# A change to a kernel

A Trainium2 kernel in raw Bass. Each change is traced through the code before it is run; then its result is given, and at the end why.

## The inputs

The reference program's inputs, by name, type and shape:

~~~text
x: float32 [16, 128, 256]
ctx_512: float32 [16, 128, 64]
L0_attn_Wk: float32 [256, 256]
L0_attn_bk: float32 [256]
L0_attn_Wv: float32 [256, 256]
L0_attn_bv: float32 [256]
L0_attn_Wr: float32 [256, 256]
L0_attn_br: float32 [256]
L0_attn_Wo: float32 [256, 256]
L0_attn_bo: float32 [256]
L0_attn_tmk: float32 [1, 1, 256]
L0_attn_tmv: float32 [1, 1, 256]
L0_attn_tmr: float32 [1, 1, 256]
L0_attn_time_decay: float32 [256]
L0_attn_time_first: float32 [256]
L0_ffn_rn_pre1: float32 [256]
L0_ffn_rn_pre2: float32 [256]
L0_ffn_rn_post1: float32 [256]
L0_ffn_rn_post2: float32 [256]
L0_ffn_rn_post: float32 [256]
L0_ffn_w_gate: float32 [256, 1024]
L0_ffn_w_up: float32 [256, 1024]
L0_ffn_w_down: float32 [1024, 256]
L0_ffn_router_w: float32 [256, 8]
L0_ffn_router_scale: float32 [256]
L0_ffn_per_expert_scale: float32 [8]
L0_ffn_we_gate: float32 [8, 256, 128]
L0_ffn_we_up: float32 [8, 256, 128]
L0_ffn_we_down: float32 [8, 128, 256]
L1_attn_Wq: float32 [2048, 256]
L1_attn_Wk: float32 [512, 256]
L1_attn_Wv: float32 [512, 256]
L1_attn_Wo: float32 [256, 2048]
L1_attn_qn_w: float32 [128]
L1_attn_kn_w: float32 [128]
L1_xattn_Wq: float32 [256, 256]
L1_xattn_Wkv_expand: float32 [512, 64]
L1_xattn_Wout: float32 [256, 256]
L1_ffn_w_gate: float32 [1024, 256]
L1_ffn_w_up: float32 [1024, 256]
L1_ffn_w_down: float32 [256, 1024]
~~~

## The kernel

This version passes the check below. Parts that the changes do not touch are left out, as marked.

~~~python
from contextlib import ExitStack
import numpy as np
import concourse.bass as bass
from concourse import mybir
ALU = mybir.AluOpType
ACT = mybir.ActivationFunctionType
AX = mybir.AxisListType
F32 = mybir.dt.float32
BF16 = mybir.dt.bfloat16
F32R = mybir.dt.float32r
P = 128
NB = 16
D = 256
KC = D // P
GB = 4
NG = NB // GB
BANK = 512
# ... lines 18 to 23 stand in the diff
CTX = KV_HEADS * HD
HIDDEN = 1024
HC = HIDDEN // P
EXPERTS, TOP = 8, 2
HEADS, KVH, DH = 16, 4, 128
WINDOW, THETA = 64, 10000.0
XHEADS, XHD = 16, 16
FVEC = ["L0_attn_bk", "L0_attn_bv", "L0_attn_br", "L0_attn_tmk", "L0_attn_tmv", "L0_attn_tmr",
        "L0_attn_time_decay", "L0_attn_time_first", "L0_ffn_rn_pre1", "L0_ffn_rn_pre2",
        "L0_ffn_router_scale"]
BK, BV, BR, TMK, TMV, TMR, DECAY, FIRST, PRE1, PRE2, RSCALE = (2 * i for i in range(len(FVEC)))
# ... lines 35 to 42 left out
CONST = {}
# ... lines 44 to 48 left out
CONST_N = _at
class Net:
    pass
def need(engine, sem, count):
    if not isinstance(count, int) or count > 0:
        engine.wait_ge(sem, count)
class Own:
    def __init__(self, engine, sem):
        self.engine, self.sem, self.n = engine, sem, 0
    def did(self, instruction):
        instruction.then_inc(self.sem, 1)
        self.n += 1
        return self.n
    def wait(self, n=None):
        self.engine.wait_ge(self.sem, self.n if n is None else n)
    def again(self):
        self.wait()
        self.engine.sem_clear(self.sem)
        self.n = 0
def wide(column, shape):
    return column.unsqueeze(len(shape) - 1).broadcast_to(shape)
def in_place(nc, name, place, shape):
    return nc.alloc_sbuf_tensor_at(name, shape, F32R, offset=place)
def rounds(engine, one):
    one(0, True, False)
    with engine.Fori(1, NG - 1) as g:
        one(g, False, False)
# ... lines 76 to 96 stand in the diff
        nc.sync.dma_start(tile[:], source).then_inc(net.in_late, 16)
def aggregate(dve, net, done):
    for b in range(NB):
        dve.bn_aggr(net.mean_var[:, b, :], net.stats[:, b, :]).then_inc(done, 1)
def inverse_root(pool, own, out, value, scratch, scale, eps, half):
    own.wait(own.did(pool.tensor_scalar(scratch, value, scale, eps, ALU.mult, ALU.add)))
    return pool.tensor_tensor(out, scratch, half, ALU.pow)
def scale_of(pool, own, net, scratch, aggregated, ready, first, end):
    of = slice(first, end)
    pool.wait_ge(aggregated, end)
    inverse_root(pool, own, net.rstd[:, of], net.mean_var[:, of, 1], scratch[:, of], 1.0, LN_EPS,
                 net.half[:, of]).then_inc(ready, 1)
def layer_norm_scale(pool, own, net, scratch, aggregated, ready, head):
    for first, end in ((0, head), (head, NB)):
        scale_of(pool, own, net, scratch, aggregated, ready, first, end)
def rwkv(nc, net, sem):
# ... lines 113 to 230 stand in the diff
                                       start=(c == 0), stop=(c == KC - 1))
# ... lines 232 to 346 stand in the diff
                    dve.wait_ge(out_ready, 2 * g + j // 2 + 1)
                    b = GB * g + j
                    dve.tensor_tensor(net.x[:, b, :], net.x[:, b, :], ps[:, j // 2, (j % 2) * D:(j % 2) * D + D],
                                      ALU.add).then_inc(added, 1)
# ... lines 351 to 358 stand in the diff
                    own.did(dve.bn_stats(net.stats[:, b, :], net.x[:, b, :]))
# ... lines 360 to 393 stand in the diff
        self.units, self.lag, self.at = units, lag, at
    def unit(self, t, u):
        last = isinstance(t, int) and t == NB - 1
        return (self.units + 1) * t + u + 1 + (u + self.lag > self.at and not last)
    def head(self, t):
        if isinstance(t, int) and t == 0:
            return 0
        return (self.units + 1) * t - self.units + self.at - self.lag + 1
    def unit_bank(self, t, s, u):
        return self.unit(t if isinstance(t, int) else s + 2, u) % 2
    def head_bank(self, t, s):
        return self.head(t if isinstance(t, int) else s + 2) % 2
def pairs(engine, one, steps=NB):
# ... lines 407 to 415 left out
def gqa(nc, net, sem):
    U, RINGS, PTS = KV_HEADS, 4, 8
    VW = 32
    SCALE = float(HD) ** -0.5
    LAG = 3
    PARTS = 4
# ... lines 422 to 427 left out
    def bank(number, t, *at):
        return TR + number(t if isinstance(t, int) else 2, *at) % 2
    with ExitStack() as ctx:
        def sb(name, shape, dt=F32):
            return ctx.enter_context(nc.sbuf_tensor(name, shape, dt))
        h_tok, h_parts = sb("gq_h_tok", [P, 2, D]), sb("gq_h_parts", [P, U * 4, PARTS, HD], F32R)
# ... lines 434 to 441 left out
        scratch = sb("gq_scratch", [P, NB])
        ps = ctx.enter_context(nc.psum_tensor("gq_psum", [P, 8, BANK], F32))
        TR, O = 4, 6
        aggregated = sem("gq_aggregated")
        rstd_ready = sem("gq_rstd")
# ... lines 447 to 453 left out
        normed = sem("gq_normed")
        turned = sem("gq_turned")
        taken = sem("gq_taken")
# ... lines 457 to 465 left out
        added = sem("gq_added")
# ... lines 467 to 471 left out
        def _(sp):
            def fetch(t):
                sp.dma_start(keys[:], net.dram["ctx_keys"][t]).then_inc(keys_in, 16)
            def one(t, s, first, last):
                sp.wait_ge(keys_split, t + 1)
                if not last:
                    fetch(t + 1)
                if isinstance(t, int) and t < 2:
                    sp.wait_ge(zeroed, t + 1)
                need(sp, scored, U * (t - 1))
                for j in range(4):
# ... lines 483 to 490 stand in the diff
            odd = net.const[:, CONST["odd"]].broadcast_to([P, U * P])
            ones = wide(net.ones[:, 0:U * 4], [P, U * 4, 2 * HD]).rearrange("p u (a d) -> p u a d", d=HD)
            def split_keys(t, s):
                pool.wait_ge(keys_in, 16 * (t + 1))
                if not (isinstance(t, int) and t == 0):
                    pool.wait_ge(keys_set[1 - s], set_by(t - 1, 1 - s))
                own.wait(own.did(pool.tensor_tensor(key_parts[:], keys[:], odd, ALU.mult)))
                pool.tensor_tensor(key_parts[:], keys[:], key_parts[:].bitcast(F32),
                                   ALU.subtract).then_inc(keys_split, 1)
            def split_h(t, s):
                h = h_tok[:, s].rearrange("p (u d) -> p u d", d=HD).unsqueeze(2).broadcast_to([P, U * 4, 2, HD])
                pool.wait_ge(normed, t + 1)
                if not (isinstance(t, int) and t == 0):
                    pool.wait_ge(turned, half(t - 1, 1) + 1)
                own.wait(own.did(pool.tensor_tensor(h_parts[:, :, 0:2, :], h, ones, ALU.mult)))
                pool.tensor_tensor(h_parts[:, :, 2:4, :], h, h_parts[:, :, 0:2, :].bitcast(F32),
                                   ALU.subtract).then_inc(h_split, 1)
            def add(t):
                pool.wait_ge(out_read, 2 * t + 2)
                pool.tensor_tensor(net.x[:, t, :], net.x[:, t, :], out.rearrange("p c g j d -> p (c g j d)"),
                                   ALU.add).then_inc(added, 1)
# ... lines 512 to 598 left out
        def _(act):
# ... lines 600 to 604 left out
            def weigh(t, u):
                act.wait_ge(shifted, U * t + u + 1)
                act.activation(weights[:, u % RINGS], weights[:, u % RINGS], ACT.Exp,
                               scale=SCALE).then_inc(weighed, 1)
            def take(t, s, u):
                act.wait_ge(turned, unit(t, u) + 1)
                need(act, attended, 2 * (t - 1) + u // 4 + 1)
                act.activation(weights_t[:, u % PTS], ps[:, bank(unit, t, u), :],
                               ACT.Copy).then_inc(taken, 1)
# ... lines 614 to 634 left out
        def _(dve):
            def normalise(t, s):
                need(dve, h_split, t - 1)
                dve.tensor_scalar(h_tok[:, s, :], net.x[:, t, :], net.mean_var[:, t, 0:1],
                                  net.rstd[:, bass.ds(t, 1)], ALU.subtract, ALU.mult).then_inc(normed, 1)
            def rows(u):
# ... lines 641 to 645 left out
            def shift(t, s, u):
# ... lines 647 to 657 left out
            def divide(t, c):
                dve.wait_ge(inverted, 2 * t + c + 1)
                need(dve, added, t)
                dve.tensor_tensor(out[:, c], heads(c)[:, :, :, 0:HD], wide(rsum[:, c], [P, 4, 4, HD]),
                                  ALU.mult).then_inc(out_read, 1)
# ... lines 663 to 701 left out
def experts(nc, net, sem):
    STEPS = HC + EXPERTS
    with ExitStack() as ctx:
        def sb(name, shape, dt=F32):
            return ctx.enter_context(nc.sbuf_tensor(name, shape, dt))
        h_tok, h_t = sb("ex_h_tok", [P, GB, D]), sb("ex_h_t", [P, KC, GB * P])
        h_high, h_low = sb("ex_h_high", [P, KC, GB * P], F32R), sb("ex_h_low", [P, KC, GB * P], F32R)
# ... lines 709 to 712 left out
        w_high = {n: sb(f"ex_{n}_high", w.shape, F32R) for n, w in raw.items()}
        w_low = {n: in_place(nc, f"ex_{n}_low", net.places[n], w.shape) for n, w in raw.items()}
        dense, mixture = sb("ex_dense", [P, GB, D]), sb("ex_mixture", [P, GB, D])
        junk = sb("ex_junk", [P, D])
        squares, norm = sb("ex_squares", [P, 3, GB]), sb("ex_norm", [P, 3, GB])
        scratch, scratch2 = sb("ex_scratch", [P, NB]), sb("ex_scratch2", [P, NB])
# ... lines 719 to 723 left out
        ps = ctx.enter_context(nc.psum_tensor("ex_psum", [P, 8, BANK], F32))
        ROUTER = 6
        aggregated = sem("ex_aggregated")
        rstd_ready = sem("ex_rstd")
        normed = sem("ex_normed")
        turned = sem("ex_turned")
        taken = sem("ex_taken")
        h_split = sem("ex_h_split")
        w_rounded = sem("ex_w_rounded")
        w_split = sem("ex_w_split")
# ... lines 734 to 763 left out
            def link(instruction):
                own.wait(own.did(instruction))
# ... lines 766 to 774 left out
            def normalise(g, n):
                pool.wait_ge(squared, 3 * GB * g + GB * (n + 1))
                link(pool.tensor_tensor(scratch3[:], squares[:, n], eps[:], ALU.add))
                pool.tensor_tensor(norm[:, n], scratch3[:], net.half[:, 0:GB], ALU.pow).then_inc(norm_ready, 1)
                own.again()
# ... lines 780 to 860 left out
            def take(g):
                act.wait_ge(turned, g + 1)
                need(act, up_full, STEPS * g)
                for c in range(KC):
                    act.activation(h_t[:, c, :], ps[:, c, :], ACT.Copy).then_inc(taken, 1)
                for c in range(KC):
                    act.activation(h_high[:, c, :], ps[:, c, :], ACT.Copy).then_inc(h_split, 1)
# ... lines 868 to 915 left out
            def link(instruction):
                own.wait(own.did(instruction))
            def normalise(g):
                need(dve, turned, g)
                for j in range(GB):
                    b = GB * g + j
                    h = dve.tensor_scalar(h_tok[:, j, :], net.x[:, b, :], net.mean_var[:, b, 0:1],
                                          net.rstd[:, bass.ds(b, 1)], ALU.subtract, ALU.mult)
                h.then_inc(normed, 1)
# ... lines 925 to 1046 left out
def windowed(nc, net, sem):
# ... lines 1048 to 1052 left out
    PJ, SC, TR, AV, OUT = 0, 2, 4, 6, 7
# ... lines 1054 to 1062 left out
    with ExitStack() as ctx:
        def sb(name, shape, dt=F32):
            return ctx.enter_context(nc.sbuf_tensor(name, shape, dt))
        h_tok, h_high = sb("wi_h_tok", [P, 2, D]), sb("wi_h_high", [P, 2, KC, P], F32R)
        h_low = sb("wi_h_low", [P, 2, KC, P], F32R)
# ... lines 1068 to 1074 left out
        w_high = {n: sb(f"wi_w{n}_high", w.shape, F32R) for n, w in raw_w.items()}
        w_low = {n: in_place(nc, f"wi_w{n}_low", net.places[f"w{n}"], w.shape) for n, w in raw_w.items()}
        tables = {n: sb(f"wi_{n}", [P, DH]) for n in ("cos_q", "sin_q", "cos_k", "sin_k")}
        sums, scale = sb("wi_sums", [P, 3, 4]), sb("wi_scale", [P, 5, 4])
        top, bias = sb("wi_top", [P, 2, 4]), sb("wi_bias", [P, 2, 4])
        total, inverse = sb("wi_total", [P, 2, 4]), sb("wi_inverse", [P, 2, 4])
        scratch, scratch2 = sb("wi_scratch", [P, NB]), sb("wi_scratch2", [P, 4])
        eps = sb("wi_eps", [P, 4])
        mask, ident_b = sb("wi_mask", [P, 4, P], BF16), sb("wi_ident", [P, P], BF16)
        ps = ctx.enter_context(nc.psum_tensor("wi_psum", [P, 8, BANK], F32))
        aggregated = sem("wi_aggregated")
        rstd_ready = sem("wi_rstd")
        tables_ready = sem("wi_tables")
        w_rounded = sem("wi_w_rounded")
# ... lines 1089 to 1091 left out
        normed = sem("wi_normed")
        projected = sem("wi_projected")
# ... lines 1094 to 1099 left out
        turned = sem("wi_turned")
# ... lines 1101 to 1110 left out
        output = sem("wi_output")
        added = sem("wi_added")
# ... lines 1113 to 1140 left out
            def link(instruction):
                own.wait(own.did(instruction))
# ... lines 1143 to 1165 left out
            def normalise(t, g):
                pool.wait_ge(inverted, U * t + g + 1)
                pool.tensor_tensor(weights[:, g % 2], weights[:, g % 2], wide(inverse[:, g % 2], [P, 4, P]),
                                   ALU.mult).then_inc(normalised, 1)
# ... lines 1170 to 1393 left out
            def link(instruction):
                own.wait(own.did(instruction))
            def normalise(t, s):
                if not (isinstance(t, int) and t < 2):
                    dve.wait_ge(turned, number("h", t - 2) + 1)
                dve.tensor_scalar(h_tok[:, s, :], net.x[:, t, :], net.mean_var[:, t, 0:1],
                                  net.rstd[:, bass.ds(t, 1)], ALU.subtract, ALU.mult).then_inc(normed, 1)
# ... lines 1401 to 1520 left out
def cross(nc, net, sem):
    U, VW = 4, 32
    SCALE = float(XHD) ** -0.5
    ORDER = [("p", 0), ("p", 1), ("p", 2), ("p", 3), ("h", 0), ("o", 0)]
    TR, AV, PJ = 4, 6, 7
# ... lines 1526 to 1533 left out
    with ExitStack() as ctx:
        def sb(name, shape, dt=F32):
            return ctx.enter_context(nc.sbuf_tensor(name, shape, dt))
        h_tok, h_t = sb("cr_h_tok", [P, 2, D]), sb("cr_h_t", [P, KC, P])
# ... lines 1538 to 1544 left out
        scratch = sb("cr_scratch", [P, NB])
        mask, ident_b = sb("cr_mask", [P, 4, P], BF16), sb("cr_ident", [P, P], BF16)
        ps = ctx.enter_context(nc.psum_tensor("cr_psum", [P, 8, BANK], F32))
        aggregated = sem("cr_aggregated")
        rstd_ready = sem("cr_rstd")
# ... lines 1550 to 1552 left out
        normed = sem("cr_normed")
        turned = sem("cr_turned")
        taken = sem("cr_taken")
        projected = sem("cr_projected")
# ... lines 1557 to 1564 left out
        out_ready = sem("cr_out_ready")
# ... lines 1566 to 1568 left out
        added = sem("cr_added")
# ... lines 1570 to 1573 left out
            def one(t, s, first, last):
                need(sp, projected, 2 * (t - 1))
                sp.dma_start(context[:, s], net.dram["ctx_t"][t]).then_inc(context_in[s], 16)
# ... lines 1577 to 1744 left out
            def weigh(t, s, u):
                act.wait_ge(shifted, U * t + u + 1)
                act.activation(weights[:, s, u], weights[:, s, u], ACT.Exp, scale=SCALE).then_inc(weighed, 1)
# ... lines 1748 to 1788 left out
        def _(dve):
            own = Own(dve, own_dve)
            def link(instruction):
                own.wait(own.did(instruction))
            def normalise(t, s):
                if begun(t, 2):
                    dve.wait_ge(turned, number("h", t - 2) + 1)
                dve.tensor_scalar(h_tok[:, s, :], net.x[:, t, :], net.mean_var[:, t, 0:1],
                                  net.rstd[:, bass.ds(t, 1)], ALU.subtract, ALU.mult).then_inc(normed, 1)
            def shift(t, s, u):
                dve.wait_ge(scored, U * t + u + 1)
                rows = ps[:, u, :].rearrange("p (j t) -> p j t", t=P)
# ... lines 1801 to 1805 left out
            def divide(t):
# ... lines 1807 to 1841 left out
def silu_ffn(nc, net, sem):
    with ExitStack() as ctx:
        def sb(name, shape, dt=F32):
            return ctx.enter_context(nc.sbuf_tensor(name, shape, dt))
        h_tok = sb("ff_h_tok", [P, GB, D])
        h_high, h_low = sb("ff_h_high", [P, KC, GB * P], F32R), sb("ff_h_low", [P, KC, GB * P], F32R)
        gated = sb("ff_gated", [P, 2, BANK])
        high, low = sb("ff_hidden_high", [P, 2, BANK], F32R), sb("ff_hidden_low", [P, 2, BANK], F32R)
        scratch = sb("ff_scratch", [P, NB])
        ps = ctx.enter_context(nc.psum_tensor("ff_psum", [P, 8, BANK], F32))
        DOWN, TURN = 4, 6
        aggregated = sem("ff_aggregated")
        rstd_ready = sem("ff_rstd")
        normed = sem("ff_normed")
        turned = sem("ff_turned")
# ... lines 1857 to 1863 left out
        added = sem("ff_added")
# ... lines 1865 to 1926 left out
        def _(act):
            def take(g):
                act.wait_ge(turned, g + 1)
                need(act, up_full, HC * g)
                for c in range(KC):
                    act.activation(h_high[:, c, :], ps[:, TURN + c, :], ACT.Copy).then_inc(h_split, 1)
# ... lines 1933 to 1945 left out
        def _(dve):
            def normalise(g):
# ... lines 1948 to 1959 left out
            def one(g, first, last):
# ... lines 1961 to 1965 left out
                for q in range(HC):
# ... lines 1967 to 1974 left out
                    dve.tensor_tensor(low[:, q % 2, :], gated[:, q % 2, :], high[:, q % 2, :].bitcast(F32),
                                      ALU.subtract).then_inc(low_ready, 1)
# ... lines 1977 to 1979 left out
            dve.wait_ge(rstd_ready, 1)
            normalise(0)
            dve.wait_ge(rstd_ready, 2)
            rounds(dve, one)
            finish(NG - 1)
def decoder(nc, dram):
    with ExitStack() as ctx:
        def sb(name, shape, dt=F32):
            return ctx.enter_context(nc.sbuf_tensor(name, shape, dt))
        def placed(name, shape):
            net.places[name] = nc.sbuf_base
            return sb(name, shape)
# ... lines 1992 to 1998 stand in the diff
        net.mean_var, net.rstd = sb("mean_var", [P, NB, 2]), sb("rstd", [P, NB])
        net.ones, net.half = sb("ones", [P, P]), sb("minus_half", [P, NB * EXPERTS])
# ... lines 2001 to 2007 stand in the diff
            def early_sb(name, shape):
                net.places[name] = nc.sbuf_base
                return early.enter_context(nc.sbuf_tensor(name, shape, F32))
# ... lines 2011 to 2019 stand in the diff
        net.gate1, net.up1 = placed("gate1", [P, KC, HIDDEN]), placed("up1", [P, KC, HIDDEN])
        net.down1 = placed("down1", [P, HC, D])
        windowed(nc, net, sem)
        net.gate1_high, net.up1_high = sb("gate1_high", [P, KC, HIDDEN], F32R), sb("up1_high", [P, KC, HIDDEN], F32R)
        net.down1_high = sb("down1_high", [P, HC, D], F32R)
        net.gate1_low, net.up1_low, net.down1_low = (
            in_place(nc, f"{n}_low", net.places[n], w.shape)
# ... lines 2027 to 2029 left out
def constants():
    const = np.zeros((P, CONST_N), np.float32)
# ... lines 2032 to 2035 left out
    const[:, CONST["cos"]] = np.tile(np.cos(angle.astype(np.float64)), 2)
# ... lines 2037 to 2069 left out
def kernel(**inputs):
# ... lines 2071 to 2073 left out
    arrays, dram = {}, {}
    for name, a in laid_out(inputs).items():
        a = np.ascontiguousarray(a)
        arrays[f"in_{name}_dram"] = a
        dram[name] = nc.dram_tensor(f"in_{name}_dram", a.shape, mybir.dt.from_np(a.dtype), kind="ExternalInput").ap()
    dram["out"] = nc.dram_tensor("out_0_dram", (NB, P, D), F32, kind="ExternalOutput").ap()
# ... lines 2080 to 2082 left out
~~~

## The check

Each version is built for the chip and then run in the instruction-level simulator with its race detector on. The run must end, and the outputs must be finite and agree with the reference within bounds. A version can fail by a data race, a semaphore race, a deadlock, NaN or inf, wrong values, a read of memory that it has not written, or a refusal by the build. The simulator fills memory that was never written with NaN and refuses most reads of bytes that still belong to an earlier tile. The race detector takes semaphore waits and drains, with what follows from them, as order. Queue order serves between TensorE's matmuls and transposes, except in the row-tile case below; on another engine it does not order a compute instruction's write after an earlier compute instruction's read, whatever the distance. It also counts as data races, when nothing orders them, two engines on one PSUM bank and 32-partition quadrant, reads included; two matmuls from different row tiles of one tiling mode into one bank and quadrant; and two Pool instructions in which different Q7 cores both read or both write the same 16 partitions, the cores being counted from each operand's start partition. A wait on an engine's compute instruction covers its earlier compute instructions. Most reads of SBUF or PSUM bytes last written under another tensor's name are refused, padding included.

## Change 1, to the kernel above

~~~diff
--- before.py
+++ after.py
@@ -18,6 +18,7 @@
 LN_EPS = 1e-5
 RMS_EPS = 1e-6
 FAR = -1e30
+CAP = 40.0
 ROW = P + 1
 CHUNK = GB * ROW
 Q_HEADS, KV_HEADS, HD = 32, 8, 8
@@ -76,21 +77,28 @@
     one(NG - 1, False, True)
 def load(nc, net):
     sp, dram = nc.sync, net.dram
-    sp.dma_start(net.fvec[:], dram["fvec"]).then_inc(net.in_small, 16)
-    sp.dma_start(net.const[:], dram["const"]).then_inc(net.in_small, 16)
-    sp.dma_start(net.rows[:], dram["rows"]).then_inc(net.in_small, 16)
-    for g in range(NG):
+    def load_x(g):
         sp.dma_start(net.x[:, GB * g:GB * g + GB, :],
                      dram["x"].rearrange("b t d -> t b d")[:, GB * g:GB * g + GB, :]).then_inc(net.in_x[g], 16)
-        if g == 0:
-            sp.dma_start(net.rwkv_w[:], dram["rwkv_w"]).then_inc(net.in_rwkv, 16)
+    sp.dma_start(net.fvec[:], dram["fvec"]).then_inc(net.in_fvec, 16)
+    load_x(0)
+    sp.dma_start(net.rwkv_w[:, 0], dram["rwkv_w"][:, 0]).then_inc(net.in_rwkv[0], 16)
+    sp.dma_start(net.const[:], dram["const"]).then_inc(net.in_const, 16)
+    for m in (1, 2):
+        sp.dma_start(net.rwkv_w[:, m], dram["rwkv_w"][:, m]).then_inc(net.in_rwkv[m], 16)
+    for g in range(1, NG):
+        load_x(g)
+    sp.dma_start(net.rwkv_w[:, 3], dram["rwkv_w"][:, 3]).then_inc(net.in_rwkv[3], 16)
+    sp.dma_start(net.rows[:], dram["rows"]).then_inc(net.in_rows, 16)
     sp.dma_start(net.ctx[:], dram["ctx"].rearrange("b t d -> t b d")).then_inc(net.in_ctx, 16)
     sp.dma_start(net.router_w[:], dram["router_w"]).then_inc(net.in_ffn0, 16)
     for tile, source in ((net.gate0, dram["gate0"]), (net.up0, dram["up0"]), (net.down0, dram["down0"]),
                          (net.egate, dram["egate"]), (net.eup, dram["eup"]), (net.edown, dram["edown"])):
         sp.dma_start(tile[:], source).then_inc(net.in_ffn0, 16)
-    for tile, source in ((net.wq, dram["wq"]), (net.wk, dram["wk"]), (net.wv, dram["wv"]), (net.wo, dram["wo"])):
-        sp.dma_start(tile[:], source).then_inc(net.in_attn1, 16)
+def load_attn1(nc, net, names):
+    for name in names:
+        tile = {"wq": net.wq, "wk": net.wk, "wv": net.wv, "wo": net.wo}[name]
+        nc.sync.dma_start(tile[:], net.dram[name]).then_inc(net.in_attn1, 16)
 def load_late(nc, net):
     for tile, source in ((net.xwq, net.dram["xwq"]), (net.xwkv, net.dram["xwkv"]), (net.xwout, net.dram["xwout"]),
                          (net.gate1, net.dram["gate1"]), (net.up1, net.dram["up1"]), (net.down1, net.dram["down1"])):
@@ -113,118 +121,127 @@
     with ExitStack() as ctx:
         def sb(name, shape, dt=F32):
             return ctx.enter_context(nc.sbuf_tensor(name, shape, dt))
-        row_tile = [P, KC * GB * ROW]
+        row_tile, dense = [P, KC * GB * ROW], [P, KC, GB * P]
         h_tok = sb("rw_h_tok", [P, GB, D])
-        hp = sb("rw_h_padded", row_tile)
-        diff, peak = sb("rw_diff", [P, KC, GB * P]), sb("rw_peak", [P, KC, GB * P])
-        w_mix = sb("rw_w_mix", [P, 3, KC, D])
+        h_full = sb("rw_h_full", dense)
+        h_high, h_low = sb("rw_h_high", row_tile, F32R), sb("rw_h_low", row_tile, F32R)
+        w_high = in_place(nc, "rw_w_high", net.places["wq"], [P, 3, 2, KC, D])
+        w_low = in_place(nc, "rw_w_low", net.places["wo"], [P, 3, 2, KC, D])
         k, v, er = sb("rw_k", row_tile), sb("rw_v", row_tile), sb("rw_exp_minus_r", row_tile)
         decay = sb("rw_decay", row_tile)
         state = {n: sb(f"rw_{n}", [P, KC * GB * ROW + 1]) for n in ("pp", "aa", "bb")}
+        z, rho = sb("rw_z", dense), sb("rw_rho", dense)
         e1, e2, e2v = sb("rw_e1", row_tile), sb("rw_e2", row_tile), sb("rw_e2v", row_tile)
-        f1, f2 = sb("rw_f1", row_tile), sb("rw_f2", row_tile)
-        rw = sb("rw_out", [P, KC, GB * P])
+        num, den, rw = sb("rw_num", dense), sb("rw_den", dense), sb("rw_out", dense)
         neg_br, exp_decay = sb("rw_neg_br", [P, KC]), sb("rw_exp_decay", [P, KC])
-        scratch = sb("rw_scratch", [P, NB])
+        neg_decay, keep = sb("rw_neg_decay", [P, KC]), sb("rw_keep", [P, 3 * KC])
+        scratch, shift = sb("rw_scratch", [P, NB]), sb("rw_shift", [P, NB])
         ps = ctx.enter_context(nc.psum_tensor("rw_psum", [P, 8, BANK], F32))
         preset = sem("rw_preset")
         decay_exp = sem("rw_decay_exp")
         constants = sem("rw_constants")
         aggregated = sem("rw_aggregated")
         rstd_ready = sem("rw_rstd")
+        shift_ready = sem("rw_shift_ready")
+        w_rounded, w_split = sem("rw_w_rounded"), sem("rw_w_split")
         normed = sem("rw_normed")
         turned = sem("rw_turned")
         padded = sem("rw_padded")
-        w_mixed = sem("rw_w_mixed")
-        differed = sem("rw_differed")
+        lowered = sem("rw_lowered")
         projected = sem("rw_projected")
         taken = sem("rw_taken")
-        exponent = sem("rw_exponent")
+        z_ready, capped = sem("rw_z_ready"), sem("rw_capped")
         weight = sem("rw_weight")
+        e2v_ready = sem("rw_e2v_ready")
         v_read, er_read = sem("rw_v_read"), sem("rw_er_read")
         rw_ready = sem("rw_ready")
         out_ready = sem("rw_out_ready")
+        biased = sem("rw_biased")
         added = sem("rw_added")
-        biased = sem("rw_biased")
         own_dve, own_pool, own_act = sem("rw_own_dve"), sem("rw_own_pool"), sem("rw_own_act")
         block = ctx.enter_context(nc.Block("rwkv"))
         @block.sync
         def _(sp):
             load(nc, net)
-        def flat(tile):
-            return tile[:, 0:KC * GB * ROW]
         def tokens(tile, back=0, c=None):
-            rows = flat(tile).rearrange("p (g w) -> p g w", w=ROW)[:, :, 1 - back:ROW - back]
+            rows = tile[:, 0:KC * GB * ROW].rearrange("p (g w) -> p g w", w=ROW)[:, :, 1 - back:ROW - back]
             return rows if c is None else rows[:, GB * c:GB * c + GB, :]
-        def now(name, c=None):
-            rows = state[name][:, 1:1 + KC * GB * ROW].rearrange("p (g w) -> p g w", w=ROW)[:, :, 1:ROW]
-            return rows if c is None else rows[:, GB * c:GB * c + GB, :]
+        def chunk(tile, c, at=0):
+            return tile[:, CHUNK * c + at:CHUNK * c + at + CHUNK]
         def before(name, c=None):
             return tokens(state[name], 0, c)
         def pads(tile):
-            return flat(tile).rearrange("p (g w) -> p g w", w=ROW)[:, :, 0:1]
+            return tile[:, 0:KC * GB * ROW].rearrange("p (g w) -> p g w", w=ROW)[:, :, 0:1]
         def by_row(tile, c=None):
-            rows = tile.rearrange("p c (j t) -> p (c j) t", t=P)
+            rows = tile[:].rearrange("p c (j t) -> p (c j) t", t=P)
             return rows if c is None else rows[:, GB * c:GB * c + GB, :]
+        def by_pair(tile, i):
+            return tile[:, :, 2 * P * i:2 * P * i + 2 * P]
         def col(base, c):
             return net.fvec[:, base + c:base + c + 1]
         @block.gpsimd
         def _(pool):
             own = Own(pool, own_pool)
-            for tile, value in ((hp, 0.0), (e1, 0.0), (e2, 0.0), (e2v, 0.0), (k, FAR), (decay, 0.0)):
-                pool.memset(tile[:], value).then_inc(preset, 1)
-            pool.memset(net.ones[:], 1.0).then_inc(preset, 1)
-            pool.memset(state["pp"][:, 0:1], FAR).then_inc(preset, 1)
-            for name in ("aa", "bb"):
-                pool.memset(state[name][:, 0:1], 0.0).then_inc(preset, 1)
+            pool.memset(decay[:], 0.0).then_inc(preset, 1)
+            for tile, value in ((h_high.bitcast(F32), 0.0), (h_low.bitcast(F32), 0.0), (k, FAR),
+                                (e1, 0.0), (e2, 0.0), (e2v, 0.0)):
+                pool.memset(pads(tile), value).then_inc(preset, 1)
             own.did(pool.memset(net.half[:], -0.5))
             own.wait(own.n)
             scale_of(pool, own, net, scratch, aggregated, rstd_ready, 0, GB)
-            def differ(g, first, last):
-                pool.wait_ge(padded, KC * (g + 1))
-                need(pool, projected, 3 * g)
-                pool.tensor_tensor(by_row(diff[:]), tokens(hp), tokens(hp, 1), ALU.subtract).then_inc(differed, 1)
+            pool.memset(net.ones[:], 1.0).then_inc(preset, 1)
+            def lower(g):
+                pool.wait_ge(padded, 2 * KC * (g + 1))
+                pool.tensor_tensor(tokens(h_low), by_row(h_full), tokens(h_high).bitcast(F32),
+                                   ALU.subtract).then_inc(lowered, 1)
+            def one(g, first, last):
+                pool.wait_ge(weight, 3 * g + 1)
+                pool.wait_ge(taken, 3 * KC * g + 2 * KC)
+                pool.tensor_tensor(tokens(e2v), tokens(e2), tokens(v), ALU.mult).then_inc(e2v_ready, 1)
+                if not last:
+                    lower(g + 1)
                 if first:
-                    scale_of(pool, own, net, scratch, aggregated, rstd_ready, GB, NB)
-                if first:
-                    pool.wait_ge(net.in_small, 16 * 3)
+                    pool.wait_ge(net.in_rows, 16)
                 x = net.x[:, bass.ds(GB * g, GB), :]
                 bo = net.rows[:, ROWS["L0_attn_bo"]].unsqueeze(1).broadcast_to([P, GB, D])
                 pool.wait_ge(normed, g + 1)
                 pool.tensor_tensor(x, x, bo, ALU.add).then_inc(biased, 1)
-            rounds(pool, differ)
+            lower(0)
+            scale_of(pool, own, net, scratch, aggregated, rstd_ready, GB, NB)
+            rounds(pool, one)
         @block.tensor
         def _(pe):
             def turn(g):
                 pe.wait_ge(normed, g + 1)
-                need(pe, added, GB * (g - 1))
-                need(pe, padded, KC * g)
+                need(pe, added, GB * (g - 2))
+                need(pe, padded, 2 * KC * g)
                 for c in range(KC):
                     for j in range(GB):
                         mm = pe.transpose(ps[:, c, j * P:j * P + P], h_tok[:, j, c * P:c * P + P], ident)
                 mm.then_inc(turned, 1)
-            def project(g, which):
-                pe.wait_ge(padded, KC * (g + 1))
-                for m in which:
-                    need(pe, taken, 3 * KC * (g - 1) + KC * (m + 1))
-                    for oc in range(KC):
-                        for c in range(KC):
-                            pe.matmul(ps[:, 2 + 2 * m + oc, :].rearrange("p (j t) -> p j t", t=P),
-                                      net.rwkv_w[:, m, c, oc * P:oc * P + P], tokens(hp, 1, c),
-                                      start=(c == 0), stop=False)
-                    pe.wait_ge(differed, g + 1)
-                    if isinstance(g, int) and g == 0:
-                        pe.wait_ge(w_mixed, KC * (m + 1))
-                    for oc in range(KC):
-                        for c in range(KC):
-                            mm = pe.matmul(ps[:, 2 + 2 * m + oc, :], w_mix[:, m, c, oc * P:oc * P + P], diff[:, c, :],
-                                           start=False, stop=(c == KC - 1))
+            def project(g, m):
+                first = isinstance(g, int) and g == 0
+                for oc in range(KC):
+                    need(pe, taken, 3 * KC * (g - 1) + KC * m + oc + 1)
+                    bank = ps[:, 2 + 2 * m + oc, :].rearrange("p (j t) -> p j t", t=P)
+                    pe.wait_ge(padded, 2 * KC * (g + 1))
+                    for step, (w, h) in enumerate(((w_high, h_high), (w_low, h_high), (w_high, h_low))):
+                        if first:
+                            pe.wait_ge((w_rounded, w_split, w_split)[step], 2 * KC * (m + 1))
+                        if step == 2:
+                            pe.wait_ge(lowered, g + 1)
+                        for now in range(2):
+                            for c in range(KC):
+                                mm = pe.matmul(bank, w[:, m, now, c, oc * P:oc * P + P], tokens(h, 1 - now, c),
+                                               start=(step == 0 and now == 0 and c == 0),
+                                               stop=(step == 2 and now == 1 and c == KC - 1))
                     mm.then_inc(projected, 1)
-            def output(g, h_padded):
-                pe.wait_ge(rw_ready, g + 1)
-                pe.wait_ge(padded, h_padded)
+            def output(g, last):
+                if not last:
+                    pe.wait_ge(padded, 2 * KC * (g + 3))
                 need(pe, added, GB * g)
                 for j in range(GB):
+                    pe.wait_ge(rw_ready, 2 * g + j // 2 + 1)
                     out = ps[:, j // 2, (j % 2) * D:(j % 2) * D + D]
                     for c in range(KC):
                         mm = pe.matmul(out, rw[:, c, j * P:j * P + P], net.rwkv_w[:, 3, c, :],
@@ -232,115 +249,138 @@
                     if j % 2 == 1:
                         mm.then_inc(out_ready, 1)
             ident = net.const[:, CONST["ident"]]
-            pe.wait_ge(net.in_small, 16 * 3)
-            pe.wait_ge(net.in_rwkv, 16)
-            pe.wait_ge(preset, 10)
+            pe.wait_ge(net.in_const, 16)
+            pe.wait_ge(preset, 8)
             def one(g, first, last):
                 if not last:
                     turn(g + 1)
-                    project(g + 1, (0, 1))
-                output(g, KC * (g + 2 - last))
+                    project(g + 1, 0)
+                if first:
+                    pe.wait_ge(net.in_rwkv[3], 16)
+                else:
+                    output(g - 1, last)
                 if not last:
-                    project(g + 1, (2,))
+                    project(g + 1, 1)
+                    project(g + 1, 2)
             turn(0)
-            project(0, (0, 1, 2))
+            for m in range(3):
+                project(0, m)
             rounds(pe, one)
+            output(NG - 1, True)
         @block.scalar
         def _(act):
+            own = Own(act, own_act)
+            def round_w(m):
+                act.wait_ge(net.in_rwkv[m], 16)
+                for now in range(2):
+                    for c in range(KC):
+                        factor = col(TMK + 2 * m, c) if now else keep[:, KC * m + c:KC * m + c + 1]
+                        act.activation(w_high[:, m, now, c, :], net.rwkv_w[:, m, c, :], ACT.Copy,
+                                       scale=factor).then_inc(w_rounded, 1)
+            def normalise(g):
+                need(act, turned, g)
+                for j in range(GB):
+                    b = GB * g + j
+                    h = act.activation(h_tok[:, j, :], net.x[:, b, :], ACT.Identity,
+                                       bias=shift[:, bass.ds(b, 1)], scale=net.rstd[:, bass.ds(b, 1)])
+                h.then_inc(normed, 1)
             def pad_h(g):
                 act.wait_ge(turned, g + 1)
-                need(act, projected, 3 * g)
-                for c in range(KC):
-                    act.activation(tokens(hp, 0, c), ps[:, c, :].rearrange("p (j t) -> p j t", t=P),
+                need(act, projected, 3 * KC * g)
+                for c in range(KC):
+                    act.activation(tokens(h_high, 0, c), ps[:, c, :].rearrange("p (j t) -> p j t", t=P),
                                    ACT.Copy).then_inc(padded, 1)
+                need(act, lowered, g)
+                for c in range(KC):
+                    act.activation(h_full[:, c, :], ps[:, c, :], ACT.Copy).then_inc(padded, 1)
             def take(g, m):
                 tile, func, bias, scale, read, times = (
-                    (k, ACT.Identity, lambda c: col(BK, c), 1.0, exponent, 2 * 4),
+                    (k, ACT.Identity, lambda c: col(BK, c), 1.0, z_ready, KC),
                     (v, ACT.Identity, lambda c: col(BV, c), 1.0, v_read, 1),
                     (er, ACT.Exp, lambda c: neg_br[:, c:c + 1], -1.0, er_read, 1))[m]
-                act.wait_ge(projected, 3 * g + m + 1)
                 need(act, read, times * g)
                 for c in range(KC):
+                    act.wait_ge(projected, 3 * KC * g + KC * m + c + 1)
                     act.activation(tokens(tile, 0, c),
                                    ps[:, 2 + 2 * m + c, :].rearrange("p (j t) -> p j t", t=P),
                                    func, bias=bias(c), scale=scale).then_inc(taken, 1)
-            def weigh(g, n, tile):
-                act.wait_ge(exponent, 2 * 4 * g + 2 * (n + 1))
-                act.activation(tokens(tile), tokens(tile), ACT.Exp).then_inc(weight, 1)
-            act.wait_ge(net.in_small, 16 * 3)
+            def weigh(g):
+                for c in range(KC):
+                    act.wait_ge(z_ready, KC * g + c + 1)
+                    own.did(act.activation(tokens(e2, 0, c), by_row(z, c), ACT.Relu,
+                                           bias=neg_decay[:, c:c + 1], scale=-1.0))
+                for c in range(KC):
+                    own.did(act.activation(tokens(e1, 0, c), by_row(z, c), ACT.Relu, bias=exp_decay[:, c:c + 1]))
+                own.wait(own.n - KC)
+                act.activation(tokens(e2), tokens(e2), ACT.Exp, scale=-1.0).then_inc(weight, 1)
+                own.wait()
+                act.activation(tokens(e1), tokens(e1), ACT.Exp, scale=-1.0).then_inc(weight, 1)
+                act.wait_ge(capped, KC * (g + 1))
+                act.activation(rho[:], rho[:], ACT.Exp).then_inc(weight, 1)
+            act.wait_ge(net.in_fvec, 16)
             act.activation(exp_decay[:], net.fvec[:, DECAY:DECAY + KC], ACT.Exp).then_inc(decay_exp, 1)
-            act.wait_ge(constants, 1)
-            act.wait_ge(preset, 10)
+            act.wait_ge(constants, 2)
+            round_w(0)
+            act.wait_ge(shift_ready, 1)
+            normalise(0)
+            act.wait_ge(preset, 8)
+            pad_h(0)
+            round_w(1)
+            round_w(2)
+            act.wait_ge(decay_exp, 2)
+            for m in range(3):
+                take(0, m)
+            act.wait_ge(shift_ready, 2)
             def one(g, first, last):
-                take(g, 0)
-                take(g, 1)
-                weigh(g, 0, e1)
-                weigh(g, 1, e2)
-                weigh(g, 2, f1)
-                weigh(g, 3, f2)
+                if not last:
+                    normalise(g + 1)
+                weigh(g)
                 if not last:
                     pad_h(g + 1)
-                take(g, 2)
-            pad_h(0)
+                    for m in range(3):
+                        take(g + 1, m)
+                own.again()
             rounds(act, one)
         @block.vector
         def _(dve):
             own = Own(dve, own_dve)
-            def link(instruction):
-                own.wait(own.did(instruction))
-            def normalise(g):
-                need(dve, turned, g)
-                for j in range(GB):
-                    b = GB * g + j
-                    h = dve.tensor_scalar(h_tok[:, j, :], net.x[:, b, :], net.mean_var[:, b, 0:1],
-                                          net.rstd[:, bass.ds(b, 1)], ALU.subtract, ALU.mult)
-                h.then_inc(normed, 1)
-            def scan(g, more, first):
-                dve.wait_ge(taken, 3 * KC * g + KC)
-                link(dve.tensor_tensor_scan(state["pp"][:, 1:], flat(decay), flat(k), FAR, ALU.add, ALU.max))
-                need(dve, rw_ready, g)
-                for c in range(KC):
-                    dve.scalar_tensor_tensor(tokens(e1, 0, c), before("pp", c), neg_exp_decay(c),
-                                             now("pp", c), ALU.add, ALU.subtract).then_inc(exponent, 1)
-                for c in range(KC):
-                    dve.tensor_tensor(tokens(e2, 0, c), tokens(k, 0, c), now("pp", c),
-                                      ALU.subtract).then_inc(exponent, 1)
-                if more is not None:
-                    normalise(more)
-                for c in range(KC):
-                    own.did(dve.scalar_tensor_tensor(by_row(peak[:], c), tokens(k, 0, c), col(FIRST, c),
-                                                     before("pp", c), ALU.add, ALU.max))
+            def scan(g):
+                for c in range(KC):
+                    dve.wait_ge(taken, 3 * KC * g + c + 1)
+                    own.did(dve.tensor_tensor_scan(chunk(state["pp"], c, 1), chunk(decay, c), chunk(k, c), FAR,
+                                                   ALU.add, ALU.max))
+                for c in range(KC):
+                    own.wait(own.n - KC + 1 + c)
+                    dve.tensor_tensor(by_row(z, c), tokens(k, 0, c), before("pp", c),
+                                      ALU.subtract).then_inc(z_ready, 1)
+                for c in range(KC):
+                    dve.wait_ge(z_ready, KC * g + c + 1)
+                    dve.tensor_scalar(rho[:, c, :], z[:, c, :], col(FIRST, c), CAP,
+                                      ALU.add, ALU.min).then_inc(capped, 1)
+            def divide(g):
+                for i in range(2):
+                    own.did(dve.reciprocal(by_pair(den, i), by_pair(den, i)))
+                    own.wait()
+                    dve.tensor_tensor(by_pair(rw, i), by_pair(num, i), by_pair(den, i),
+                                      ALU.mult).then_inc(rw_ready, 1)
+            def accumulate(g):
+                dve.wait_ge(weight, 3 * g + 2)
+                own.did(dve.tensor_tensor_scan(state["bb"][:, 1:], e1[:], e2[:], 0.0, ALU.mult, ALU.add))
+                dve.wait_ge(e2v_ready, g + 1)
+                own.did(dve.tensor_tensor_scan(state["aa"][:, 1:], e1[:], e2v[:], 0.0, ALU.mult, ALU.add))
+                dve.wait_ge(weight, 3 * g + 3)
+                own.wait(own.n - 1)
+                own.did(dve.tensor_tensor(by_row(den), before("bb"), by_row(rho), ALU.add))
+                own.wait(own.n - 1)
+                dve.tensor_tensor(tokens(e2v), by_row(rho), tokens(v), ALU.mult).then_inc(v_read, 1)
                 own.wait()
-                for c in range(KC):
-                    dve.tensor_tensor(tokens(f1, 0, c), before("pp", c), by_row(peak[:], c),
-                                      ALU.subtract).then_inc(exponent, 1)
-                for c in range(KC):
-                    dve.scalar_tensor_tensor(tokens(f2, 0, c), tokens(k, 0, c), col(FIRST, c),
-                                             by_row(peak[:], c), ALU.add, ALU.subtract).then_inc(exponent, 1)
-                if not first:
-                    add(g - 1)
-                dve.wait_ge(weight, 4 * g + 2)
-                dve.wait_ge(taken, 3 * KC * g + 2 * KC)
-                link(dve.tensor_tensor(tokens(e2v), tokens(e2), tokens(v), ALU.mult))
-                link(dve.tensor_tensor_scan(state["aa"][:, 1:], flat(e1), flat(e2v), 0.0, ALU.mult, ALU.add))
-                own.did(dve.tensor_tensor_scan(state["bb"][:, 1:], flat(e1), flat(e2), 0.0, ALU.mult, ALU.add))
-                dve.wait_ge(weight, 4 * g + 4)
+                dve.wait_ge(taken, 3 * KC * (g + 1))
+                own.did(dve.scalar_tensor_tensor(by_row(den), tokens(er), 1.0, by_row(den), ALU.add, ALU.mult))
+                dve.wait_ge(v_read, g + 1)
+                own.did(dve.tensor_tensor(by_row(num), before("aa"), tokens(e2v), ALU.add))
+                own.wait(own.n - 1)
+                dve.engine_nop().then_inc(er_read, 1)
                 own.wait()
-                own.did(dve.tensor_tensor(tokens(e1), tokens(f1), before("aa"), ALU.mult))
-                dve.tensor_tensor(tokens(e2v), tokens(f2), tokens(v), ALU.mult).then_inc(v_read, 1)
-                own.did(dve.tensor_tensor(tokens(e2), tokens(f1), before("bb"), ALU.mult))
-                own.wait(own.n - 1)
-                dve.wait_ge(v_read, g + 1)
-                own.did(dve.tensor_tensor(tokens(e1), tokens(e1), tokens(e2v), ALU.add))
-                own.wait(own.n - 1)
-                link(dve.tensor_tensor(tokens(e2), tokens(e2), tokens(f2), ALU.add))
-                dve.wait_ge(taken, 3 * KC * (g + 1))
-                dve.scalar_tensor_tensor(tokens(e2), tokens(er), 1.0, tokens(e2), ALU.add,
-                                         ALU.mult).then_inc(er_read, 1)
-                dve.wait_ge(er_read, g + 1)
-                link(dve.reciprocal(tokens(e2), tokens(e2)))
-                need(dve, out_ready, 2 * g)
-                dve.tensor_tensor(by_row(rw[:]), tokens(e1), tokens(e2), ALU.mult).then_inc(rw_ready, 1)
             def add(g):
                 dve.wait_ge(biased, g + 1)
                 for j in range(GB):
@@ -351,8 +391,6 @@
                 for j in range(GB):
                     dve.wait_ge(added, GB * g + j + 1)
                     dve.bn_stats(net.stats[:, GB * g + j, :], net.x[:, GB * g + j, :])
-            def neg_exp_decay(c):
-                return flat(decay)[:, CHUNK * c + 1:CHUNK * c + 2]
             def statistics(g):
                 dve.wait_ge(net.in_x[g], 16)
                 for b in range(GB * g, GB * g + GB):
@@ -360,34 +398,54 @@
                 own.wait()
                 for b in range(GB * g, GB * g + GB):
                     dve.bn_aggr(net.mean_var[:, b, :], net.stats[:, b, :]).then_inc(aggregated, 1)
-            dve.wait_ge(net.in_small, 16 * 3)
+            def find_shift(first, end):
+                dve.wait_ge(aggregated, end)
+                dve.scalar_tensor_tensor(shift[:, first:end], net.mean_var[:, first:end, 0], -1.0,
+                                         net.rstd[:, first:end], ALU.mult, ALU.mult).then_inc(shift_ready, 1)
+            def split_w(m):
+                dve.wait_ge(net.in_rwkv[m], 16)
+                for now in range(2):
+                    for c in range(KC):
+                        factor = col(TMK + 2 * m, c) if now else keep[:, KC * m + c:KC * m + c + 1]
+                        dve.wait_ge(w_rounded, 2 * KC * m + KC * now + c + 1)
+                        dve.scalar_tensor_tensor(w_low[:, m, now, c, :], net.rwkv_w[:, m, c, :], factor,
+                                                 w_high[:, m, now, c, :].bitcast(F32), ALU.mult,
+                                                 ALU.subtract).then_inc(w_split, 1)
+            dve.wait_ge(net.in_fvec, 16)
             dve.tensor_scalar(neg_br[:], net.fvec[:, BR:BR + KC], -1.0, None, ALU.mult).then_inc(constants, 1)
-            dve.wait_ge(preset, 10)
+            dve.tensor_scalar(keep[:], net.fvec[:, TMK:TMK + 3 * KC], -1.0, 1.0, ALU.mult,
+                              ALU.add).then_inc(constants, 1)
+            statistics(0)
             dve.wait_ge(decay_exp, 1)
+            dve.tensor_scalar(neg_decay[:], exp_decay[:], -1.0, None, ALU.mult).then_inc(decay_exp, 1)
+            dve.wait_ge(constants, 2)
+            dve.wait_ge(rstd_ready, 1)
+            find_shift(0, GB)
+            split_w(0)
+            dve.wait_ge(preset, 8)
             for c in range(KC):
                 own.did(dve.tensor_scalar(tokens(decay, 0, c), tokens(decay, 0, c), exp_decay[:, c:c + 1], -1.0,
                                           ALU.add, ALU.mult))
             own.did(dve.memset(pads(decay), FAR))
-            own.wait()
-            statistics(0)
-            dve.wait_ge(rstd_ready, 1)
-            dve.wait_ge(aggregated, GB)
-            normalise(0)
-            statistics(1)
-            dve.wait_ge(net.in_rwkv, 16)
-            for m, tm in enumerate((TMK, TMV, TMR)):
-                for c in range(KC):
-                    dve.tensor_scalar(w_mix[:, m, c, :], net.rwkv_w[:, m, c, :], col(tm, c), None,
-                                      ALU.mult).then_inc(w_mixed, 1)
-            for g in range(2, NG):
+            split_w(1)
+            split_w(2)
+            for g in range(1, NG):
                 statistics(g)
             dve.wait_ge(rstd_ready, 2)
-            dve.wait_ge(aggregated, NB)
+            find_shift(GB, NB)
+            dve.wait_ge(shift_ready, 2)
+            own.wait()
             own.again()
             def one(g, first, last):
-                scan(g, None if last else g + 1, first)
+                scan(g)
+                if not first:
+                    divide(g - 1)
+                accumulate(g)
+                if not first:
+                    add(g - 1)
                 own.again()
             rounds(dve, one)
+            divide(NG - 1)
             add(NG - 1)
 class Ring:
     def __init__(self, units, lag, at):
@@ -483,8 +541,12 @@
                     sp.dma_start(kbd[32 * j:32 * j + 32, s, :, j, :].bitcast(F32),
                                  key_parts[32 * j:32 * j + 32].bitcast(F32).rearrange("p (u t) -> p u t", t=P)
                                  ).then_inc(keys_set[s], 16)
+                if isinstance(t, int) and t < 2:
+                    load_attn1(nc, net, (("wq", "wk"), ("wv", "wo"))[t])
             fetch(0)
             pairs(sp, one)
+            for spent in net.spent:
+                sp.sem_clear(spent)
         @block.gpsimd
         def _(pool):
             own = Own(pool, own_pool)
@@ -1992,7 +2054,7 @@
         def sem(name):
             return ctx.enter_context(nc.semaphore(name))
         net = Net()
-        net.dram, net.places = dram, {}
+        net.dram, net.places, net.spent = dram, {}, []
         net.fvec, net.rows, net.const = sb("fvec", [P, KC * len(FVEC)]), sb("rows", [P, ROWS_N]), sb("const", [P, CONST_N])
         net.x, net.ctx = sb("x", [P, NB, D]), sb("ctx", [P, NB, CTX])
         net.stats = sb("stats", [P, NB, 6])
@@ -2001,7 +2063,8 @@
         net.router_w = sb("router_w", [P, KC, EXPERTS])
         net.wq, net.wk = placed("wq", [P, KC, HEADS * DH]), placed("wk", [P, KC, KVH * DH])
         net.wv, net.wo = placed("wv", [P, KC, KVH * DH]), placed("wo", [P, HEADS, D])
-        net.in_small, net.in_rwkv, net.in_ctx = sem("in_small"), sem("in_rwkv"), sem("in_ctx")
+        net.in_fvec, net.in_const, net.in_rows = sem("in_fvec"), sem("in_const"), sem("in_rows")
+        net.in_rwkv, net.in_ctx = [sem(f"in_rwkv{m}") for m in range(4)], sem("in_ctx")
         net.in_ffn0, net.in_attn1, net.in_late = sem("in_ffn0"), sem("in_attn1"), sem("in_late")
         net.in_x = [sem(f"in_x{g}") for g in range(NG)]
         with ExitStack() as early:
@@ -2011,9 +2074,13 @@
             net.gate0, net.up0 = early_sb("gate0", [P, KC, HIDDEN]), early_sb("up0", [P, KC, HIDDEN])
             net.egate, net.eup = early_sb("egate", [P, KC, HIDDEN]), early_sb("eup", [P, KC, HIDDEN])
             net.down0, net.edown = early_sb("down0", [P, HC, D]), early_sb("edown", [P, EXPERTS, D])
-            with nc.sbuf_tensor("rwkv_w", [P, 4, KC, D], F32) as net.rwkv_w:
-                rwkv(nc, net, sem)
-            gqa(nc, net, sem)
+            with ExitStack() as first_stage:
+                def sem_of_first(name):
+                    net.spent.append(first_stage.enter_context(nc.semaphore(name)))
+                    return net.spent[-1]
+                with nc.sbuf_tensor("rwkv_w", [P, 4, KC, D], F32) as net.rwkv_w:
+                    rwkv(nc, net, sem_of_first)
+                gqa(nc, net, sem)
             experts(nc, net, sem)
         net.xwq, net.xwout = sb("xwq", [P, KC, D]), sb("xwout", [P, KC, D])
         net.xwkv, net.own_last = sb("xwkv", [CTX, 2 * D]), sem("own_last")
~~~

### Trace

1. Hunks, in order.
 - CAP = 40.0 is added.
 - `load` is split over in_fvec, in_const, in_rows and in_rwkv[0..3]. The wq/wk/wv/wo loads leave it for `load_attn1`.
 - rwkv SBUF tiles: new h_full, h_high/h_low (F32R), w_high/w_low laid over wq/wo, z, rho, num, den, keep, neg_decay and shift. hp, diff, peak, w_mix, f1 and f2 go.
 - Pool, PE, Act and DVE programs of rwkv are rewritten. PSUM banks 0-1 serve turn and output, banks 2-7 project.
 - gqa's SP loads the attention weights at t=0,1 and clears `net.spent`.
 - decoder gives rwkv's semaphores the scope of `first_stage`.

2. Placement. w_high holds 3*2*2*256*4 = 12288 B, and wq holds 2*2048*4 = 16384 B. wo is 16*256*4 = 16384 B, so w_low fits as well. Neither tile runs into its neighbour. Later `load_attn1` writes all of wq and wo under their own names. New tiles take 28736 B plus about 100, and 26720 B go, so growth is about 2 KiB. The full total needs ROWS_N and CONST_N, which are left out.

3. Does `load_attn1` race with PE reads of w_high? It runs in gqa's block, after rwkv's. gqa's SP starts with an unguarded `fetch(0)` into a tile reusing rwkv's space, which relies on the block boundary as order. The DMAs also follow `sp.wait_ge(keys_split, t + 1)`. How Block ends is not printed; nothing printed contradicts a boundary.

4. Unwritten bytes: the memset of `state[...][:, 0:1]` is gone. `before` is `tokens(state, 0)`, columns 1..128 of each 129-wide row, and the scans write from column 1. Column 0 is never read. `tokens(h, 1)` reads the pad column, which is memset for h_high and h_low. e1, e2, e2v and k pads are memset; their token columns are written before the scans. decay is memset whole, then its pads become FAR.

5. Preset: decay 1, six pads 7, ones 8. The ones memset follows scale_of(0, GB), which needs aggregated 4. DVE runs `statistics(0)` before `dve.wait_ge(preset, 8)`, and Act reaches its preset wait after normalise(0), which needs only shift_ready 1. No cycle there.

6. Startup weights. Act round_w(0) needs constants 2, both from DVE. DVE split_w(0) needs w_rounded 1..4. PE project(0,0) waits w_rounded 4, w_split 4, lowered 1; Pool lower(0) waits padded 4, given by pad_h(0). round_w(1) and round_w(2) follow pad_h(0), whose turned 1 needs only normed 1 and PE's in_const and preset.

7. Arithmetic. now=1 uses tm with back 0, now=0 uses 1-tm with the previous token; FVEC gives TMK=6, TMV=8, TMR=10, matching keep's slice. z = k - pp. e2 = exp(-relu(-z - exp_decay)) and e1 = exp(-relu(z + exp_decay)) equal exp(k - pp_new) and exp(pp - exp_decay - pp_new). At the first token z is about 1e30, so e1 = 0, e2 = 1, and rho is capped at e^40, about 2.4e17; num/den gives v/(1 + er). Beyond the cap the old state weighs e^-40. Finite and accurate.

8. Act's own counts: e2 halves 1,2, e1 halves 3,4. `own.wait(own.n - KC)` waits 2 before exp(e2), then 4 before exp(e1). `capped` KC*(g+1) guards rho.

9. DVE counts, middle trip g=1: pp scans 1,2, with waits 1 then 2 before z. divide(0) takes 3,4. bb is 5, aa 6. Wait 5, den 7; wait 6, then e2v is overwritten after aa has read it. Wait 7, den is 8; v_read guards e2v before num, 9; wait 8 before the nop raises er_read. `own.again` waits 9. At g=0 the counts are two lower. In the last trip they match, and the final divide starts from zero.

10. divide lost `need(dve, out_ready, 2*g)`. Could rw be overwritten while PE reads it? divide(1) runs in one(2); one(1) ended with add(0), which waits out_ready 1 and 2, all of output(0). For divide(3), after one(3), add(2) has waited out_ready 6. The removed wait is covered. den written in accumulate(g) against divide's reads: waiting for bb covers the earlier DVE instructions.

11. Banks 0-1. In PE one(1): turn(2) waits added 0 and padded 8; output(0) waits padded 12, so Act has read turn(2). In one(2): turn(3) waits added 4, so DVE has read output(0); output(1) waits padded 16. one(3) has no turn; output(2) waits added 8, then output(3) added 12. Within output, DVE reads bank 0 while PE writes bank 1. Could Act's pad reads meet DVE's add reads? turn waited for the earlier adds, and the next output waits for the pads. No overlap.

12. Banks 2-7: project(g) waits taken 6(g-1)+2m+oc+1, exactly the Act read of that bank in the preceding group, and Act waits the matching projected count. Each group starts once and ends at step 2.

13. Remaining reuse. k waits z_ready 2g. v waits v_read g, whose instruction follows e2v_ready, covering Pool's read. er waits er_read. h_high waits projected 6g, h_full waits lowered g, and lower's padded wait carries PE's reads of h_low. Act's e1/e2 rewrite follows z_ready of the next group, after DVE's reads. Pool's e2v rewrite follows weight 3g+1, hence DVE's num.

14. Cycle search at g=1: turn(2) needs normalise(2), which needs turned 2 from one(0). project(2,0) needs pad_h(2), after weigh(1), fed by DVE scan(1), and lower(2), after weight 4. output(0) needs divide(0), ahead of accumulate(1). add(0) comes last on DVE and needs only output(0) and biased 1. No return edge.

15. Normalisation: Act computes rstd*x - mean*rstd with shift from `find_shift`. shift_ready 2 precedes group 1. Pool's bias write waits normed, and the statistics reads are covered by aggregated 16.

16. Cleared semaphores: at rwkv's end the last nop's er_read is covered by divide's own waits, and added by bn_stats. SP clears after gqa's pairs, before `first_stage` releases. Does early release while gqa's semaphores live upset the allocator? The Trainium skill does not say; no printed line shows a fault. Operands: Act Copy takes a [P,1] scale, Pool touches no PSUM, and DVE's add has one PSUM input.

17. Weighing: no fault was found. The riskiest access is divide's write of rw, closed by add's `dve.wait_ge(out_ready, 2 * g + j // 2 + 1)` one trip earlier. Residual risk lies in builder handling of handle `bitcast` and semaphore reuse. The forecast is a pass.

Verdict before the run: it passes the check (chance of passing: 86 in 100).

### Result

The version passed the check.

## Why change 1 passed

A near version failed with a data race:

~~~text
RaceCondition: Single-core race (core 0)
WRITE(rw_e2v) without proper synchronization with prior op READ(rw_e2v) which is DVE instruction #60, but this WRITE is only synchronized with DVE instructions through #59.
Prior Instruction I-875 : DVE TensorScalarPtr wait:S[rw_e2v_ready]>=1 out=[dt.float32@rw_aa_set+1:[[1033, 128], [1, 1032]]] in=[dt.float32@rw_e1_set:[[1032, 128], [1, 1032]], 0, dt.float32@rw_e2v_set:[[1032, 128], [1, 1032]]] op0=AluOpType.mult reverse0=False op1=AluOpType.add reverse1=False apply_transpose=False is_tensor_scalar_addr=False is_scalar_tensor_tensor=True is_tensor_tensor_scan=True negate_second_output=False  update:S[rw_own_dve]++1
[cut]
~~~

From that version to this one:

~~~diff
--- before.py
+++ after.py
@@ -214,5 +214,5 @@
             def turn(g):
                 pe.wait_ge(normed, g + 1)
-                need(pe, added, GB * (g - 1))
+                need(pe, added, GB * (g - 2))
                 need(pe, padded, 2 * KC * g)
                 for c in range(KC):
@@ -372,4 +372,5 @@
                 own.wait(own.n - 1)
                 own.did(dve.tensor_tensor(by_row(den), before("bb"), by_row(rho), ALU.add))
+                own.wait(own.n - 1)
                 dve.tensor_tensor(tokens(e2v), by_row(rho), tokens(v), ALU.mult).then_inc(v_read, 1)
                 own.wait()
~~~

Inside `accumulate`, `e2v` is reused in place: the `aa` scan reads it, then `dve.tensor_tensor(tokens(e2v), by_row(rho), tokens(v), ALU.mult)` overwrites it on the same engine. The rule comes from the check: on any engine but TensorE, queue order does not order a compute instruction's write after an earlier compute instruction's read, whatever the distance.

In the first trip the `pp` scans take `own` counts 1 and 2, `bb` takes 3 and `aa` 4. `own.wait(own.n - 1)` before `den` waits for 3, which covers `bb` only; `den` becomes 5. The second `own.wait(own.n - 1)`, after `den`, waits for 4, so `aa` has finished reading before the overwrite. In later trips `divide` adds two, giving 5, 6 and 7.

The near version lacks that second wait. The other differing line, in `turn`, does not order the DVE's accesses to `e2v`. By the code it is a separate fault: with `GB * (g - 1)`, `turn(2)` would wait for `added` 4, which `add(0)` raises only after `output(0)`, and PE issues `output(0)` after `turn(2)`. The run shown reports only the race. Its message names the prior read as I-875, the scan writing `rw_aa` that waits on `rw_e2v_ready` at 1, which is the first trip. It is DVE instruction #60, and the write is synchronised only through #59, likely `bb`. The writer's line is cut, but the added wait stands directly before the `rho` by `v` product, the next DVE write of `e2v` after that scan.

What this race would do on a chip was not run.

The trace in hindsight. Step 9 decided the reported race: its "wait 6, then e2v is overwritten after aa has read it" is the second `own.wait(own.n - 1)` in trip g=1, where `bb` is 5, `aa` 6 and `den` 7. It is the pair that the near run reports. Steps 11 and 14 cover the other differing line, with `turn(2)` waiting for `added` 0 and no cycle at g=1. Step 17 named the `rw` write as the riskiest access; the near run broke at `e2v` instead.

Step 2's fit as a whole, step 3's order at the block boundary and step 16's early release of semaphores rested on left-out lines or builder behaviour. The pass settles them for the build and the simulator only.

To carry over. When a Vector-engine buffer is overwritten in place after a scan has read it, recount which instruction the nearest semaphore wait covers: a wait for the scan before it does not cover the reader, and queue order does not serve in this check.
